# A change to a kernel

A Trainium2 kernel in raw Bass. Each change is traced through the code before it is run; then its result is given, and at the end why.

## The kernel

This version passes the check below. Parts that the changes do not touch are left out, as marked.

~~~python
from contextlib import ExitStack
import math
import concourse.bass as bass
from concourse import mybir
B, T, S, D, H = 32, 100, 722, 512, 16
HD = D // H
F = 1536
P = 128
KD = D // P
KF = F // P
N = B * T
GT = 640
NG = N // GT
TT = GT // P
HALF = GT // 2
HALF_P = P // 2
QUADS = H // 4
# ... lines 18 to 31 left out
def wait(eng, sem, value):
    if isinstance(value, int) and value <= 0:
        return
    eng.wait_ge(sem, value)
# ... lines 36 to 40 left out
def col(base, width):
    return slice(base, base + width) if isinstance(base, int) else bass.ds(base, width)
def products(pe, out, terms, chunks, lhs, rhs):
    last = None
    for k in range(chunks):
        for n, (a, b) in enumerate(terms):
            last = pe.matmul(out, lhs(a, k), rhs(b, k),
                             start=(k == 0 and n == 0), stop=(k == chunks - 1 and n == len(terms) - 1))
    return last
SPLIT = ((0, 0), (0, 1), (1, 0))
class Split:
    def __init__(self, sb, name, shape):
        self.parts = [sb(name + "_high", shape, F32R), sb(name + "_low", shape, F32R)]
    def __getitem__(self, part):
        return self.parts[part]
def split_weights(raws, targets, staging, sem_loaded, sem_high, sem_low, present=0):
# ... lines 57 to 59 left out
    def load(sp, which=every):
        for n in which:
            wait(sp, sem_high, KD * (n - 1))
            wait(sp, sem_low, KD * (n - 1))
            sp.dma_start(staging[n % 2], raws[n]).then_inc(sem_loaded[n % 2], 16)
    def high(act, which=every, chunks=range(KD)):
        for n in which:
            for k in chunks:
                wait(act, sem_loaded[n % 2], loaded(n))
                act.activation(targets[n][0][:, k, :], staging[n % 2][:, k, :], ACT.Copy).then_inc(sem_high, 1)
    def low(dve, which=every, chunks=range(KD)):
        for n in which:
            for k in chunks:
                wait(dve, sem_high, KD * n + k + 1)
                wait(dve, sem_loaded[n % 2], loaded(n))
# ... lines 75 to 81 stand in the diff
    UNITS = 2 * HALVES + TT
    TOTAL = NG * UNITS
# ... lines 84 to 87 left out
    BLOCKS = P // 32
# ... lines 89 to 92 left out
    with ExitStack() as ctx, ExitStack() as of_attention, ExitStack() as of_units, ExitStack() as of_outputs:
        def sb(name, shape, dt=F32):
            return of_attention.enter_context(nc.sbuf_tensor("A_" + name, shape, dt))
        def right(held, name, shape, dt=F32):
            return held.enter_context(nc.sbuf_tensor(name, shape, dt, side="right"))
        def unit_sb(name, shape, dt=F32):
            return right(of_units, "A_" + name, shape, dt)
        def out_sb(name, shape, dt=F32):
            return right(of_outputs, "C_" + name, shape, dt)
        def psum(name):
            return ctx.enter_context(nc.psum_tensor("A_" + name, [P, 512], F32))
# ... lines 104 to 107 left out
        W = [Split(unit_sb, n, [P, KD, D]) for n in ("wq", "wk", "wv")]
# ... lines 109 to 111 left out
        qk_out = [[unit_sb(f"{n}_out{h}", [P, KD, HALF]) for h in range(2)] for n in "qk"]
# ... lines 113 to 119 left out
        vs = [sb(f"v{i}", [T, D]) for i in range(3)]
        e = [sb(f"e{i}", [P, H, P]) for i in range(2)]
        turned = sb("turned", [P, BLOCKS, H, 32])
        pT = [wv_raw[:, :, :].rearrange("p k n -> p (k n)").rearrange("p (a h r) -> p a h r", a=BLOCKS, r=32),
              sb("pT", [P, BLOCKS, H, 32])]
        neg_max = sb("neg_max", [T, 2, H])
        rowsum, inv = sb("rowsum", [T, 2, HH]), sb("inv", [T, 2, HH])
        oo = [sb(f"o{i}", [P, QUADS, T]) for i in range(2)]
        ps_s = ctx.enter_context(nc.psum_tensor("A_ps_s", [P, 4, 512], F32))
# ... lines 129 to 136 left out
        w_high, w_low, rows_loaded = sem("A_w_high"), sem("A_w_low"), sem("A_rows_loaded")
# ... lines 138 to 146 stand in the diff
        turn_done, pv_done, o_done = (sem("A_" + n) for n in ("turn_done", "pv_done", "o_done"))
        moved, diag_done, cleared = sem("A_moved"), sem("A_diag_done"), sem("A_cleared")
        o_stored = [sem("A_o_stored0"), sem("A_o_stored1")]
        a_freed, b_freed = sem("A_freed"), sem("B_freed")
        ARGS = 2 + H
        def block_of(r):
            h = 0 if r < HALVES else 1
            r -= 0 if h == 0 else HALVES + 2
            return r // KD, r % KD, h
        def units_before(s):
            return min(TOTAL, BEFORE + -(-TOTAL * s // B))
        def slot(s, i):
            first, last = units_before(s), units_before(s + 1)
            return range(min(first + i, last), min(first + i + 1, last) if i < 3 else last)
# ... lines 161 to 166 stand in the diff
            assert units_before(s) > last_unit(s)
            assert units_before(s + 1) > UNITS * g + V_UNIT[r // P]
        bo_b, bq_c = out_sb("bo_b", [P, D]), out_sb("bq_c", [P, KD])
        oraw, os = out_sb("oraw", [P, KD, GT]), Split(out_sb, "o", [P, KD, GT])
# ... lines 171 to 173 left out
        mv = [out_sb(f"mv{i}", [P, 2]) for i in range(2)]
# ... lines 175 to 185 stand in the diff
        ctx0 = Split(lambda n, shape, dt: nc.alloc_sbuf_tensor_at(n, shape, dt, offset=ctx_at + (n[-3:] == "low") * 4 * KD * S),
                     "D_ctx0", [P, KD, S])
        ctx0_raw = [staging[k // 2][:, :, :].rearrange("p k n -> p (k n)")[:, k % 2 * S:(k % 2 + 1) * S] for k in range(KD)]
# ... lines 189 to 205 left out
        assert KD <= NG - 1
        with nc.Block() as block:
            c_load, c_high, c_low = split_weights([r.rearrange("(k p) n -> p k n", p=P) for r in raws], norm_w + cross,
                                                  [t[:, :, :] for t in staging], w_loaded_c, w_high_c, w_low_c, present=2)
# ... lines 210 to 216 stand in the diff
                        sp.wait_ge(first_low, KD)
                    sp.dma_start(xraw[:, :, :], x_cols[:, :, col(g * GT, GT)]).then_inc(x_loaded, 16)
                def store_unit(u):
                    g, r = divmod(u, UNITS)
                    if r in V_UNIT:
# ... lines 222 to 239 stand in the diff
                    sp.wait_ge(v_stored[n % V_RING], 16 * (n // V_RING + 1))
                    sp.dma_start(vs[b % 3][:, :], v_d[col(b * T, T), :]).then_inc(v_loaded[b % 3], 16)
                def move(b):
                    sp.wait_ge(turn_done, 2 * (b + 1))
                    wait(sp, pv_done, b - 1)
                    if b == 0:
                        sp.wait_ge(cleared, 4)
                    for d in range(1, BLOCKS):
                        for a in range(d, BLOCKS):
                            j = a - d
                            sp.dma_start(pT[b % 2][32 * j:32 * (j + 1), a, :, :],
# ... lines 251 to 257 stand in the diff
                      .then_inc(o_loaded, 16)
                def load_x1(g):
                    wait(sp, r_done, TT * g)
                    sp.dma_start(xb[:, :, :], x[col(g * GT, GT), :].rearrange("(i p) n -> p i n", p=P))\
# ... lines 262 to 271 left out
                def load_ints(g):
                    for j, w in enumerate((w_gate, w_up, w_down)):
                        wait(sp, biggest_done, 3 * (g - 1) + j + 1)
                        if j < 2:
                            src, dst = w[col(g * P, P), :], ints[j][:, :]
                        else:
                            src = w[col(g * (KF // KD * P), KF // KD * P), :].rearrange("(a p) n -> p a n", p=P)
                            dst = ints[j][:, :].rearrange("p (a n) -> p a n", n=D)
# ... lines 280 to 301 left out
                def first_outputs(i):
                    sp.dma_start(oraw[:, :, i * P:(i + 1) * P],
                                 o_d.rearrange("(k p) t -> p k t", p=P)[:, :, i * P:(i + 1) * P]).then_inc(o_loaded, 16)
# ... lines 305 to 307 left out
                for s in range(B + 3):
# ... lines 309 to 311 left out
                    while asked < B and (asked <= s or asked == s + 1 and s > 0 and last_unit(asked) < units_before(s - 1)):
                        load_qk(asked)
                        asked += 1
# ... lines 315 to 318 left out
                    if s >= 4:
# ... lines 320 to 330 stand in the diff
                        first_outputs(0)
# ... lines 332 to 335 left out
                    if s == LAST_UNITS + 3:
                        sp.dma_start(bo_b[:, :], bo.rearrange("(a n) -> a n", a=1).broadcast_to([P, D]))\
                          .then_inc(b_loaded, 16)
                        sp.dma_start(bq_c[:, :], bq).then_inc(b_loaded, 16)
# ... lines 340 to 371 left out
            def _(pool):
# ... lines 373 to 377 left out
                def split_x(g, k):
                    if k == 0:
                        wait(pool, unit_done, UNITS * (g - 1))
                        pool.wait_ge(x_loaded, 16 * g)
                    pool.tensor_copy(xs[g % 2][0][:, k, :], xraw[:, k, :]).then_inc(x_high, 1)
                    pool.wait_ge(x_high, 2 + KD * (g - 1) + k)
                    pool.tensor_tensor(xs[g % 2][1][:, k, :], xraw[:, k, :], xs[g % 2][0][:, k, :].bitcast(F32),
                                       ALU.subtract).then_inc(x_low, 1)
# ... lines 386 to 390 left out
                def copy_diagonal(b, splits):
# ... lines 392 to 395 left out
                    for a in range(BLOCKS):
                        rows = slice(32 * a, 32 * (a + 1))
                        pool.tensor_copy(pT[b % 2][rows, a, :, :], turned[rows, a, :, :]).then_inc(diag_done, 1)
                    pool.wait_ge(diag_done, BLOCKS * (b + 1))
                def add_bias(g, i):
                    if i == 0:
# ... lines 402 to 407 stand in the diff
                pool.tensor_copy(xs[0][0][:, :, second], xraw[:, :, second]).then_inc(x_high, 1)
# ... lines 409 to 424 stand in the diff
                    if s >= 2:
# ... lines 426 to 429 left out
                    for g in range(2, NG):
# ... lines 431 to 451 left out
            def _(act):
                def high_w(n, k):
# ... lines 454 to 460 left out
                    act.activation(W[n][0][:, k, :], raw[:, k, :], ACT.Copy).then_inc(w_high, 1)
# ... lines 462 to 468 left out
                def take_unit(u):
                    g, r = divmod(u, UNITS)
                    act.wait_ge(unit_done, u + 1)
                    if r in V_UNIT:
                        n = TT * g + V_UNIT.index(r)
                        wait(act, v_stored[n % V_RING], 16 * (n // V_RING))
# ... lines 475 to 482 stand in the diff
                    wait(act, inv_done, 2 * (b - 1) + half + 1)
# ... lines 484 to 488 left out
                def take_result(b):
                    act.wait_ge(pv_done, b + 1)
                    wait(act, o_stored[b % 2], 16 * (b // 2))
                    act.activation(oo[b % 2][:, :, :], ps_o[:, :].rearrange("p (m t) -> p m t", m=QUADS)[:, :, 0:T],
                                   ACT.Copy).then_inc(o_done, 1)
                def high_o(g, i):
# ... lines 495 to 497 left out
                    act.activation(os[0][:, :, cols], oraw[:, :, cols], ACT.Copy).then_inc(o_high, 1)
# ... lines 499 to 727 left out
            def _(pe):
                def unit(u):
# ... lines 730 to 738 left out
                    if r in V_UNIT:
                        i = V_UNIT.index(r)
                        pe.wait_ge(w_low, 3 * KD)
                        products(pe, out[:, 0:D], SPLIT, KD,
                                 lambda a, k: x[a][:, k, i * P:(i + 1) * P],
                                 lambda a, k: W[2][a][:, k, :]).then_inc(unit_done, 1)
                        return
                    which, m, h = block_of(r)
                    pe.wait_ge(w_low, KD * which + m + 1 if which == 0 else 2 * KD)
                    products(pe, out[:, 0:HALF], SPLIT, KD,
# ... lines 749 to 755 stand in the diff
                            r = slice(HD * j, HD * (j + 1))
                            last = pe.matmul(ps_s[0:T, j, m * T:(m + 1) * T], qs[b % 2][r, m, :], ks[b % 2][r, m, :],
                                             start=True, stop=True, tile_position=(HD * j, 0))
                    last.then_inc(s_done, 1)
                def weighted_sum(b):
# ... lines 761 to 764 left out
                    for bank in range(QUADS):
                        for m in range(4):
                            c = (4 * m + bank) * HD
                            last = pe.matmul(ps_o[HD * m:HD * (m + 1), bank * P:(bank + 1) * P], vs[b % 3][:, c:c + HD],
                                             pT[b % 2][0:T, :, 4 * bank + m, :], start=True, stop=True, tile_position=(0, HD * m))
                    last.then_inc(pv_done, 1)
# ... lines 771 to 830 left out
def phase_cross_and_feed_forward(nc, sem, passed, ctxT, cq_d, held, bk, bv, o_d, x1_d, wo, bo, w_gate, w_up, w_down, biggest, out):
    ST = -(-S // P)
    LAST = S - (ST - 1) * P
    PARTS = 3
    PART = -(-S // PARTS)
    BANK_HALF = 256
    HALVES = ((0, 362), (362, S))
    PAIRS = H // 2
    KU = 2 * QUADS
# ... lines 840 to 845 stand in the diff
    QUERY_STEP = (2, 4, 6, 7)
# ... lines 847 to 855 left out
    with ExitStack() as ctx:
        W, ident, minus_half, biggest1, biggest_all, inexact, ctx0, q_stored = held
        every_weight = 2 * 2 * KD * D * 4
        one_ctx = 2 * KD * S * 4
        low = nc.sbuf_base - every_weight
        class Region:
            def __init__(self, start, end):
                self.at, self.end = start, end
            def __call__(self, name, shape, dt=F32):
                held = nc.alloc_sbuf_tensor_at(name, shape, dt, offset=self.at)
                self.at += -(-4 * math.prod(shape[1:]) // 32) * 32
                assert self.at <= self.end
                return held
        rest_size = 104512
        rest_at = (nc.sbuf_usable_end - rest_size) // 32 * 32
        inputs = Region(nc.sbuf_base, rest_at)
        even_at, odd_at = inputs.at, inputs.at + one_ctx
        inputs.at = odd_at
# ... lines 874 to 879 stand in the diff
        qs = rest("D_queries", [P, QUADS, BLOCKS, 32])
        vs = [rest("D_values0", [P, ST, D]), None]
        e = [rest(f"D_e{i}", [P, 2, ST * P]) for i in range(2)]
        turned = [rest(f"D_turned{i}", [P, BLOCKS, 4, RUN]) for i in range(2)]
        vs[1] = rest("D_values1", [P, ST, D])
        pT = [rest(f"D_pT{i}", [P, BLOCKS, 4, RUN]) for i in range(2)]
        oo = [rest(f"D_o{i}", [P, QUADS, T]) for i in range(2)]
# ... lines 887 to 906 left out
        first, odd = Region(low, even_at), Region(odd_at, raw_at)
# ... lines 908 to 920 left out
        with ExitStack() as of_attention:
            ps_s = of_attention.enter_context(nc.psum_tensor("D_ps_s", [P, 4 * PARTS * BANK_HALF], F32))
        of_head = ps_s[:, :].rearrange("p (h a c) -> p h a c", h=4, a=PARTS)
        def psum(name):
            return ctx.enter_context(nc.psum_tensor(name, [P, 512], F32))
# ... lines 926 to 929 left out
        ps_d, ps_y = psum("E_ps_d"), psum("E_ps_y")
# ... lines 931 to 936 stand in the diff
        left_bank = sem("D_left_bank")
# ... lines 938 to 944 left out
        def moved_count(quad):
# ... lines 946 to 957 stand in the diff
            for k in range(KD):
                if b > 0:
                    piece_at.setdefault(PAIRS * (b - 2) + PIECE_STEP[k], []).append((b, k))
        for s in unit_at:
            unit_at[s].sort()
        every_step = range(FIRST, STEPS + SUM_AFTER)
        turn, unit_count, before = {}, {}, []
        for s in every_step:
            for item in ([("o", sum_at[s], 0)] if sum_at.get(s, TAIL) < TAIL else []) + unit_at.get(s, []):
                turn[item] = len(before)
                before.append(item)
                if item[0] != "o":
                    unit_count[item] = len(unit_count) + 1
        def bank(*item):
            return ps_p[0] if item[0] == "o" and item[1] >= TAIL else ps_p[turn[item] % 2]
# ... lines 973 to 979 stand in the diff
                return
            kind, b, n = before[turn[item] - 2]
# ... lines 982 to 988 stand in the diff
        int_loaded = [sem(f"E_int_loaded{i}") for i in range(SLOTS)]
# ... lines 990 to 1024 left out
        def place(t, n):
            return t[n][:, :].rearrange("p (k n) -> p k n", n=FC if n < 2 * KD else D)
        with nc.Block() as block:
            @block.sync
            def _(sp):
                c_rows = ctxT.rearrange("b (k p) t -> b p k t", p=P)
                o_rows = o_d.rearrange("(m p) t -> p m t", p=P)
                q_rows = cq_d.rearrange("(m p) t -> p m t", p=P)
# ... lines 1033 to 1038 stand in the diff
                def store(b):
                    sp.wait_ge(o_done, QUADS * (b + 1))
                    sp.dma_start(o_rows[:, :, col(b * T, T)], oo[b % 2][:, :, :]).then_inc(stored[b % 2], 16)
# ... lines 1042 to 1050 left out
                def load_o(g):
                    if later(g):
                        sp.wait_ge(o_low, split_before(g))
                    sp.dma_start(oraw[:, :, :], eo_rows[:, :, col(g * GT, GT)]).then_inc(o_loaded, 16)
# ... lines 1055 to 1061 left out
                def store_out(g, i):
                    n = TT * g + i
                    sp.wait_ge(normed["b"], n + 1)
                    dst = out.rearrange("(t p) n -> t p n", p=P)
# ... lines 1066 to 1068 left out
                def load_first_outputs():
                    sp.wait_ge(u_done, max(unit_count[i] for i in unit_count if i[1] == B - 2))
                    sp.wait_ge(c_low, KD * B)
                    sp.dma_start(wo_raw[:, :, :], wo.rearrange("(k p) n -> p k n", p=P)).then_inc(wo_loaded, 16)
                    for par in range(2):
                        sp.wait_ge(stored[par], 16 * (GT * 2 // T // 2 + 1))
                    sp.dma_start(acts_raw[:, :, :], eo_rows[:, :, 0:GT]).then_inc(o_loaded, 16)
                def load_weights(n):
                    wait(sp, int_done, n - SLOTS + 1)
                    sp.dma_start(place(w_int, n), piece(n)).then_inc(int_loaded[n % SLOTS], 16)
# ... lines 1079 to 1082 left out
                sp.wait_ge(q_stored, 64 * NG)
# ... lines 1084 to 1089 stand in the diff
                        move(QUADS * b - 1)
# ... lines 1091 to 1094 left out
                    if b > 0:
# ... lines 1096 to 1101 stand in the diff
                        load_ctx(b + 2, 3)
                    move(QUADS * b + 2)
                last = QUADS * B - 1
                move(last - 4)
                sp.dma_start(bo_b[:, :], bo.rearrange("(a n) -> a n", a=1).broadcast_to([P, D])).then_inc(bo_loaded, 16)
                for i in range(TT):
                    sp.dma_start(first_x1[i][:, :], x1_d[col(i * P, P), :]).then_inc(x1_loaded[i % 2], 16)
# ... lines 1109 to 1111 left out
                sp.wait_ge(u_done, len(unit_count))
# ... lines 1113 to 1140 left out
            def _(pool):
# ... lines 1142 to 1151 left out
                def split_piece(b, k):
                    if k == 0:
                        wait(pool, u_done, max((unit_count[i] for i in unit_count if i[1] == b - 2), default=0))
                    wait_apart(pool, c_loaded[k % 2], 32 * (b - 1) + 16 * (k // 2) + 16, passed)
                    pool.tensor_copy(cs[b % 2][0][:, k, :], craw[k % 2][:, :]).then_inc(c_high, 1)
# ... lines 1157 to 1162 stand in the diff
                        pool.wait_ge(x1_loaded[i % 2], 16 * slot_count(g, i) + 16)
# ... lines 1164 to 1172 left out
                def low_h(g):
                    for u in range(HU):
# ... lines 1175 to 1182 left out
                        pool.tensor_tensor(hs[1][:, c, cols], gated[u % 2][:, :], hs[0][:, c, cols].bitcast(F32),
                                           ALU.subtract).then_inc(hl_done, 1)
                def low_of(target, source, sem_high, k, sem_low):
                    pool.wait_ge(sem_high, k + 1)
                    pool.tensor_tensor(target[1][:, k, :], source[:, k, :], target[0][:, k, :].bitcast(F32),
                                       ALU.subtract).then_inc(sem_low, 1)
                def body(g):
                    low_h(g)
                    for i in range(TT):
                        add_bias(g + 1, i)
# ... lines 1193 to 1203 stand in the diff
                for s in range(-PAIRS, MAIN):
                    if s >= 0:
                        normalise_first(s)
                    if s in queries_at:
# ... lines 1208 to 1213 stand in the diff
                pool.wait_ge(bo_loaded, 16)
# ... lines 1215 to 1232 left out
            def _(act):
                def take_keys(b, u):
                    m, (first, end) = u // 2, HALVES[u % 2]
                    act.wait_ge(u_done, unit_count["k", b, u])
                    wait(act, s_done, QUADS * (b - 1) + m + 1)
                    act.activation(ks[:, m, first:end], bank("k", b, u)[:, 0:end - first], ACT.Identity,
                                   bias=bk_c[:, m:m + 1]).then_inc(k_done, 1)
                def take_values(b, i):
                    rows = P if i < ST - 1 else LAST
                    act.wait_ge(u_done, unit_count["v", b, i])
# ... lines 1243 to 1248 stand in the diff
                    act.activation(e[n // 2 % 2][:, n % 2, 0:PARTS * PART].rearrange("p (a c) -> p a c", a=PARTS),
                                   parts_of(n), ACT.Exp, bias=neg_max[:, n % 4:n % 4 + 1],
                                   accum_out=rowsum[:, n % 4:n % 4 + 1]).then_inc(exp_done, 1)
                def normalise_second(s):
                    act.wait_ge(inv_done, 2 * s + 2)
                    head = e[s % 2][:, 1, 0:S]
                    act.activation(head, head, ACT.Copy, scale=inv[:, 2 * (s % 2) + 1:2 * (s % 2) + 2])\
                       .then_inc(norm_done[1], 1)
                def move_diagonal(s):
# ... lines 1258 to 1260 left out
                    for a in ((0, 2), (1, 3))[s % 2]:
                        rows = slice(32 * a, 32 * (a + 1))
                        act.dma_start(pT[quad % 2][rows, a, :, :], turned[quad % 2][rows, a, :, :])\
# ... lines 1264 to 1270 stand in the diff
                        move_diagonal(s)
# ... lines 1272 to 1362 left out
            def _(dve):
# ... lines 1364 to 1380 left out
                def take_result(quad):
                    b, m = quad // QUADS, quad % QUADS
                    dve.wait_ge(pv_done, quad + 1)
                    if m == 0:
# ... lines 1385 to 1395 stand in the diff
                    maximum(2 * s)
                    maximum(2 * s + 1)
                def rest_of_step(s):
                    if s in sum_at:
                        take_result(sum_at[s])
# ... lines 1401 to 1405 left out
                def step(s):
# ... lines 1407 to 1506 left out
            def _(pe):
                def keys_unit(b, u):
                    m, (first, end) = u // 2, HALVES[u % 2]
                    if u == 0:
                        pe.wait_ge(c_low, KD * (b + 1))
                    wait_bank(pe, "k", b, u)
                    products(pe, bank("k", b, u)[:, 0:end - first], SPLIT, KD,
                             lambda a, k: W[0][a][:, k, m * P:(m + 1) * P],
                             lambda a, k: cs[b % 2][a][:, k, first:end]).then_inc(u_done, 1)
# ... lines 1516 to 1528 stand in the diff
                    def part(j, a):
                        first, end = a * PART, min(a * PART + PART, S)
                        rows = slice(HD * j, HD * (j + 1))
                        return pe.matmul(of_head[:, j, a, 0:end - first],
                                         qs[rows, m, :, :].rearrange("p a q -> p (a q)"), ks[rows, m, first:end],
# ... lines 1534 to 1544 left out
                def weighted_sum(quad):
# ... lines 1546 to 1558 stand in the diff
                last = QUADS * B - 1
                def project_o(g, i):
# ... lines 1561 to 1563 left out
                    elif i == 0:
# ... lines 1565 to 1571 stand in the diff
                             lambda a, k: wos[a][:, k, :]).then_inc(y_done, 1)
                def transpose_x2(g, i):
# ... lines 1574 to 1576 left out
                    for k in range(KD):
                        last = pe.transpose(ps_t[i % 2][:, k * P:(k + 1) * P], x2[:, i, k * P:(k + 1) * P],
                                            ident[:, :])
                    last.then_inc(t_done, 1)
                def feed_forward(w, view):
                    both = ((0, 0), (0, 1))
                    def gate_and_up(g):
                        for u in range(HU):
# ... lines 1585 to 1593 left out
                            for ps, which in ((ps_g, 0), (ps_u, 1)):
                                last = products(pe, ps[u % 2][:, 0:HALF], both, KD,
# ... lines 1596 to 1656 left out
def build_decoder(nc, x, xT, ctxT, a_wq, a_wk, a_wv, a_wo, a_bo, a_w, a_v,
                  x_wq, x_bq, x_wk, x_bk, x_wv, x_bv, x_wo, x_bo, w_gate, w_up, w_down, out):
    with ExitStack() as ctx:
        def sem(name):
            return ctx.enter_context(nc.semaphore(name))
# ... lines 1662 to 1675 stand in the diff
def kernel(x, ctx_1024, L0_attn_Wq, L0_attn_Wk, L0_attn_Wv, L0_attn_Wo, L0_attn_bo, L0_attn_w, L0_attn_v,
# ... lines 1677 to 1705 left out
~~~

## The check

Each version is built for the chip and then run in the instruction-level simulator with its race detector on. The run must end, and the outputs must be finite and agree with the reference within bounds. A version can fail by a data race, a semaphore race, a deadlock, NaN or inf, wrong values, a read of memory that it has not written, or a refusal by the build. The simulator fills memory that was never written with NaN and refuses most reads of bytes that still belong to an earlier tile. The race detector takes semaphore waits and drains, with what follows from them, as order. Queue order serves between TensorE's matmuls and transposes, except in the row-tile case below; on another engine it does not order a compute instruction's write after an earlier compute instruction's read, whatever the distance. It also counts as data races, when nothing orders them, two engines on one PSUM bank and 32-partition quadrant, reads included; two matmuls from different row tiles of one tiling mode into one bank and quadrant; and two Pool instructions in which different Q7 cores both read or both write the same 16 partitions, the cores being counted from each operand's start partition. A wait on an engine's compute instruction covers its earlier compute instructions. Most reads of SBUF or PSUM bytes last written under another tensor's name are refused, padding included.

## Change 1, to the kernel above

~~~diff
--- before.py
+++ after.py
@@ -75,7 +75,7 @@
                 dve.tensor_tensor(targets[n][1][:, k, :], staging[n % 2][:, k, :],
                                   targets[n][0][:, k, :].bitcast(F32), ALU.subtract).then_inc(sem_low, 1)
     return load, high, low
-def phase_self_attention(nc, sem, passed, xT, wq, wk, wv, w, v, q_d, k_d, v_d, o_d, x, bo, bq, x1_d, cq_d, raws, cross_w,
+def phase_self_attention(nc, sem, passed, xT, wq, wk, wv, w, v, v_d, o_d, x, bo, bq, x1_d, cq_d, raws, cross_w,
                          w_gate, w_up, w_down, biggest, ctxT):
     next_w = raws[0:2]
     HALVES = 2 * KD
@@ -138,9 +138,8 @@
         next_loaded, consts = sem("A_next_loaded"), sem("A_consts")
         arg_done, arg_exp, rhat_step, rhat_done = (sem("A_" + n) for n in ("arg_done", "arg_exp", "rhat_step", "rhat_done"))
         unit_done, unit_out = sem("A_unit_done"), sem("A_unit_out")
-        qk_stored = [[sem(f"A_{n}_stored{h}") for h in range(2)] for n in "qk"]
         v_stored = [sem(f"A_v_stored{i}") for i in range(V_RING)]
-        qk_loaded = [sem("A_qk_loaded0"), sem("A_qk_loaded1")]
+        qk_loaded = [sem(f"A_qk_loaded{i}") for i in range(4)]
         v_loaded = [sem(f"A_v_loaded{i}") for i in range(3)]
         s_done, rel_done, max_done = (sem("A_" + n) for n in ("s_done", "rel_done", "max_done"))
         exp_done, inv_done, norm_done = (sem("A_" + n) for n in ("exp_done", "inv_done", "norm_done"))
@@ -161,6 +160,12 @@
         def last_unit(b):
             g, r = divmod(b * T + T - 1, GT)
             return UNITS * g + (HALVES - 1 if r < HALF else 2 * HALVES + 1)
+        def pieces(b):
+            first, end = b * T // HALF, (b * T + T - 1) // HALF
+            cuts = [b * T] + [HALF * end] * (end - first) + [b * T + T]
+            return [(c // HALF % 2, c % HALF, c - b * T, d - c) for c, d in zip(cuts, cuts[1:])]
+        def qk_count(b):
+            return 16 * sum(2 * len(pieces(c)) for c in range(b % 4, b + 1, 4))
         assert units_before(LAST_UNITS) < units_before(LAST_UNITS + 1) == TOTAL
         for s in range(B):
             g, r = divmod(s * T + T - 1, GT)
@@ -175,11 +180,11 @@
         var_eps = [out_sb(f"var_eps{i}", [P, 1]) for i in range(2)]
         rstd = [out_sb(f"rstd{i}", [P, 1]) for i in range(2)]
         x1 = out_sb("x1", [P, TT, D])
+        norm_w = [Split(lambda n, shape, dt: right(of_outputs, n, shape, dt), n, [P, KD, D]) for n in ("self_wo", "cross_wq")]
         x1s = Split(out_sb, "x1s", [P, KD, GT])
         qo = out_sb("qo", [P, KD, GT])
         ints = [out_sb(f"ints{j}", [P, F], I32) for j in range(3)]
         piece_max = out_sb("piece_max", [P, 3])
-        norm_w = [Split(lambda n, shape, dt: right(of_outputs, n, shape, dt), n, [P, KD, D]) for n in ("self_wo", "cross_wq")]
         of_attention.close()
         cross = [Split(cross_w, n, [P, KD, D]) for n in ("cross_wk", "cross_wv")]
         ctx_at = nc.sbuf_base
@@ -210,7 +215,7 @@
             @block.sync
             def _(sp):
                 x_cols = xT.rearrange("(k p) t -> p k t", p=P)
-                tiled = [d.rearrange("(m p) t -> p m t", p=P) for d in (q_d, k_d, o_d)]
+                o_tiled = o_d.rearrange("(m p) t -> p m t", p=P)
                 def load_x(g):
                     sp.wait_ge(x_low, 1 + KD * (g - 1))
                     if g == 1:
@@ -222,18 +227,13 @@
                         n = TT * g + V_UNIT.index(r)
                         sp.wait_ge(unit_out, u + 1)
                         sp.dma_start(v_d[col(n * P, P), :], v_out[n % V_RING][:, :]).then_inc(v_stored[n % V_RING], 16)
-                        return
-                    which, m, h = block_of(r)
-                    if m == KD - 1:
-                        sp.wait_ge(unit_out, u + 1)
-                        sp.dma_start(tiled[which][:, :, col(g * GT + h * HALF, HALF)], qk_out[which][h][:, :, :])\
-                          .then_inc(qk_stored[which][h], 16)
                 def load_qk(b):
-                    g, r = divmod(b * T + T - 1, GT)
                     wait(sp, s_done, b - 1)
+                    sp.wait_ge(unit_out, last_unit(b) + 1)
                     for which, dst in ((0, qs), (1, ks)):
-                        sp.wait_ge(qk_stored[which][r // HALF], 16 * (g + 1))
-                        sp.dma_start(dst[b % 2][:, :, :], tiled[which][:, :, col(b * T, T)]).then_inc(qk_loaded[b % 2], 16)
+                        for h, c, first, size in pieces(b):
+                            sp.dma_start(dst[b % 2][:, :, first:first + size], qk_out[which][h][:, :, c:c + size])\
+                              .then_inc(qk_loaded[b % 4], 16)
                 def load_v(b):
                     n = (b * T + T - 1) // P
                     wait(sp, pv_done, b - 2)
@@ -251,7 +251,7 @@
                                          turned[32 * a:32 * (a + 1), j, :, :]).then_inc(moved, 16)
                 def store_o(b):
                     sp.wait_ge(o_done, b + 1)
-                    sp.dma_start(tiled[2][:, :, col(b * T, T)], oo[b % 2][:, :, :]).then_inc(o_stored[b % 2], 16)
+                    sp.dma_start(o_tiled[:, :, col(b * T, T)], oo[b % 2][:, :, :]).then_inc(o_stored[b % 2], 16)
                 def load_o(g):
                     wait(sp, o_low, TT * g)
                     sp.dma_start(oraw[:, :, :], o_d.rearrange("(k p) t -> p k t", p=P)[:, :, col(g * GT, GT)])\
@@ -320,11 +320,11 @@
                         store_o(s - 4)
                     if 2 <= s < B + 2:
                         move(s - 2)
+                    if asked == s + 1 < B and last_unit(asked) < units_before(s + 1):
+                        load_qk(asked)
+                        asked += 1
                     if s == LAST_UNITS + 1:
                         sp.wait_ge(unit_done, TOTAL)
-                        for which in range(2):
-                            for h in range(2):
-                                sp.wait_ge(qk_stored[which][h], 16 * NG)
                         for i in range(V_RING):
                             sp.wait_ge(v_stored[i], 16 * ((TT * NG - i + V_RING - 1) // V_RING))
                         sp.sem_inc(a_freed, 1)
@@ -402,6 +402,9 @@
                         pool.wait_ge(xb_loaded, 16 * (g + TT))
                     pool.tensor_tensor(xb[:, i, :], xb[:, i, :], bo_b[:, :], ALU.add).then_inc(xb_done, 1)
                 pool.memset(minus_half[:, :], -0.5).then_inc(consts, 1)
+                for tile in e:
+                    pool.memset(tile[:, :, :], 0.0).then_inc(cleared, 1)
+                pool.memset(pT[1][:, :, :, :], 0.0).then_inc(cleared, 1)
                 second = slice(HALF, GT)
                 pool.wait_ge(first_loaded[1], 16)
                 pool.wait_ge(w_low, KD)
@@ -409,16 +412,13 @@
                 pool.wait_ge(x_high, 1)
                 pool.tensor_tensor(xs[0][1][:, :, second], xraw[:, :, second], xs[0][0][:, :, second].bitcast(F32),
                                    ALU.subtract).then_inc(x_low, 1)
-                for k in range(KD):
+                for k in range(KD - 1):
                     split_x(1, k)
-                for tile in e:
-                    pool.memset(tile[:, :, :], 0.0).then_inc(cleared, 1)
-                pool.memset(pT[1][:, :, :, :], 0.0).then_inc(cleared, 1)
-                pool.wait_ge(w_low, 3 * KD)
-                pool.memset(pT[0], 0.0).then_inc(cleared, 1)
                 pool.wait_ge(rhat_step, 2 * QUADS + 1)
                 pool.affine_select(out=rhat[:, :, :], in_=rhat[:, :, :], compare_op=ALU.is_ge, fill=-MASK,
                                    base=0, pattern=[[0, H], [-1, T]], channel_multiplier=1).then_inc(rhat_done, 1)
+                split_x(1, KD - 1)
+                pool.memset(pT[0], 0.0).then_inc(cleared, 1)
                 pool.wait_ge(cleared, 4)
                 splits = 1 + KD
                 for s in range(1, B + 2):
@@ -475,8 +475,9 @@
                         act.activation(v_out[n % V_RING][:, :], ps_u[u % 3][:, 0:D], ACT.Copy).then_inc(unit_out, 1)
                         return
                     which, m, h = block_of(r)
-                    if m == 0:
-                        wait(act, qk_stored[which][h], 16 * g)
+                    if m == 0 and g > 0:
+                        b = (HALF * (2 * g - 1 + h) - 1) // T
+                        act.wait_ge(qk_loaded[b % 4], qk_count(b))
                     act.activation(qk_out[which][h][:, m, :], ps_u[u % 3][:, 0:HALF], ACT.Copy).then_inc(unit_out, 1)
                 def exps(b, half):
                     act.wait_ge(max_done, 2 * b + half + 1)
@@ -749,7 +750,7 @@
                              lambda a, k: W[which][a][:, k, m * P:(m + 1) * P],
                              lambda a, k: x[a][:, k, h * HALF:(h + 1) * HALF]).then_inc(unit_done, 1)
                 def scores(b):
-                    pe.wait_ge(qk_loaded[b % 2], 32 * (b // 2 + 1))
+                    pe.wait_ge(qk_loaded[b % 4], qk_count(b))
                     wait(pe, rel_done, b)
                     for m in range(QUADS):
                         for j in range(4):
@@ -840,6 +841,11 @@
     BLOCKS = P // 32
     QB = T // BLOCKS
     RUN = ST * 32
+    FOURS = (B - 2) // 4
+    FOURTH_V_STEP = (5, 7, 8, 9, 11)
+    TAIL_STEP = (-2, 1, 2, 3, 6, 6, 9, 9)
+    FULL = S - LAST
+    THIRD = 32
     STEPS = PAIRS * B
     SUM_AFTER = 6
     V_STEP = (5, 6, 7, 9, 10, 11)
@@ -874,6 +880,9 @@
         cs = [ctx0, Split(inputs, "D_ctx1", [P, KD, S])]
         raw_at = inputs.at
         craw = [inputs(f"D_craw{i}", [P, S]) for i in range(2)]
+        tails_raw = inputs("D_tails_raw", [P, KD, 3 * P])
+        tails = Split(inputs, "D_tails", [P, KD, 3 * P])
+        fourth = [inputs(f"D_values_fourth{i}", [P, D]) for i in range(2)]
         rest = Region(rest_at, nc.sbuf_usable_end)
         ks = rest("D_keys", [P, QUADS, S])
         qraw = rest("D_qraw", [P, QUADS, T])
@@ -931,6 +940,8 @@
         b_loaded, consts = sem("D_b_loaded"), sem("D_consts")
         c_loaded = [sem("D_c_loaded0"), sem("D_c_loaded1")]
         c_high, c_low = sem("D_c_high"), sem("D_c_low")
+        t_loaded, t_high, t_low = sem("D_t_loaded"), sem("D_t_high"), sem("D_t_low")
+        t_clear = sem("D_t_clear")
         q_loaded, q_done = sem("D_q_loaded"), sem("D_q_done")
         u_done, k_done, v_done = sem("D_u_done"), sem("D_k_done"), sem("D_v_done")
         s_done, max_done, exp_done = sem("D_s_done"), sem("D_max_done"), sem("D_exp_done")
@@ -946,12 +957,25 @@
             return 16 * BLOCKS * BLOCKS * (quad // QUADS + 1)
         def moved_sem(quad):
             return moved[quad % QUADS]
-        unit_at, sum_at, piece_at, queries_at = {}, {}, {}, {}
+        def of_four(b):
+            return (b - 2) // 4, (b - 2) % 4 if 2 <= b < 4 * FOURS + 2 else None
+        def is_fourth(b):
+            return of_four(b)[1] == 3
+        def shares(b):
+            return of_four(b)[1] in (0, 1, 2)
+        def values_taken(b, n=None):
+            taken = sum(ST + shares(a) - is_fourth(a) for a in range(b))
+            return taken + (0 if n is None else n + 1 + (shares(b) and n == ST - 1))
+        unit_at, sum_at, piece_at, queries_at, tail_at = {}, {}, {}, {}, {}
+        for q in range(FOURS):
+            for i in range(2 * KD):
+                tail_at.setdefault(PAIRS * (4 * q + 1) + TAIL_STEP[i], []).append((q, i // 2, i % 2))
         for b in range(B):
             for u in range(KU):
                 unit_at.setdefault(PAIRS * (b - 1) + u + 2, []).append(("k", b, u))
-            for i in range(ST):
-                unit_at.setdefault(PAIRS * (b - 1) + V_STEP[i], []).append(("v", b, i))
+            for i in range(ST - is_fourth(b)):
+                step = FOURTH_V_STEP[i] if is_fourth(b) else V_STEP[i]
+                unit_at.setdefault(PAIRS * (b - 1) + step, []).append(("v", b, i))
             for m in range(QUADS):
                 sum_at[PAIRS * b + 2 * m + SUM_AFTER] = QUADS * b + m
                 queries_at[PAIRS * (b - 1) + QUERY_STEP[m]] = (b, m)
@@ -973,7 +997,7 @@
         def wait_bank(pe, *item):
             if item[0] == "o" and item[1] >= TAIL:
                 pe.wait_ge(k_done, KU * B)
-                pe.wait_ge(v_done, ST * B)
+                pe.wait_ge(v_done, values_taken(B))
                 pe.wait_ge(o_done, item[1])
                 return
             if turn[item] < 2:
@@ -982,7 +1006,7 @@
             if kind == "k":
                 pe.wait_ge(k_done, KU * b + n + 1)
             elif kind == "v":
-                pe.wait_ge(v_done, ST * b + n + 1)
+                pe.wait_ge(v_done, values_taken(b, n))
             else:
                 pe.wait_ge(o_done, b + 1)
         wo_loaded, wo_high, wo_low = sem("E_wo_loaded"), sem("E_wo_high"), sem("E_wo_low")
@@ -1033,6 +1057,15 @@
                 def load_ctx(b, k):
                     wait(sp, c_low, KD * b + k - 1)
                     sp.dma_start(craw[k % 2][:, :], c_rows[b, :, k, :]).then_inc(c_loaded[k % 2], 16)
+                def load_tails(q):
+                    wait(sp, t_low, KD * q)
+                    for i in range(3):
+                        sp.dma_start(tails_raw[:, :, i * P:i * P + LAST], c_rows[4 * q + 2 + i, :, :, FULL:S])\
+                          .then_inc(t_loaded, 16)
+                    for i in range(3):
+                        first, end = FULL + THIRD * i, min(FULL + THIRD * (i + 1), S)
+                        sp.dma_start(tails_raw[:, :, (i + 1) * P - THIRD:(i + 1) * P - THIRD + end - first],
+                                     c_rows[4 * q + 5, :, :, first:end]).then_inc(t_loaded, 16)
                 def load_q(b):
                     wait(sp, q_done, QUADS * b)
                     sp.dma_start(qraw[:, :, :], q_rows[:, :, col(b * T, T)]).then_inc(q_loaded, 16)
@@ -1084,6 +1117,8 @@
                 load_q(0)
                 load_ctx(1, 2)
                 load_ctx(1, 3)
+                sp.wait_ge(t_clear, 1)
+                load_tails(0)
                 for b in range(B - 1):
                     load_q(b + 1)
                     if b > 0:
@@ -1096,6 +1131,8 @@
                         store(b - 1)
                     if b + 2 == B:
                         load_first_outputs()
+                    if b % 4 == 3 and (b + 1) // 4 < FOURS:
+                        load_tails((b + 1) // 4)
                     move(QUADS * b + 1)
                     if b + 2 < B:
                         load_ctx(b + 2, 2)
@@ -1157,6 +1194,16 @@
                     pool.wait_ge(c_high, KD * b + k + 1)
                     pool.tensor_tensor(cs[b % 2][1][:, k, :], craw[k % 2][:, :],
                                        cs[b % 2][0][:, k, :].bitcast(F32), ALU.subtract).then_inc(c_low, 1)
+                def split_tails(q, k, low):
+                    if k == 0 and not low:
+                        wait(pool, u_done, unit_count["v", 4 * q, ST - 1] if q else 0)
+                        pool.wait_ge(t_loaded, 96 * (q + 1))
+                    if not low:
+                        pool.tensor_copy(tails[0][:, k, :], tails_raw[:, k, :]).then_inc(t_high, 1)
+                    else:
+                        pool.wait_ge(t_high, KD * q + k + 1)
+                        pool.tensor_tensor(tails[1][:, k, :], tails_raw[:, k, :], tails[0][:, k, :].bitcast(F32),
+                                           ALU.subtract).then_inc(t_low, 1)
                 last = QUADS * B - 1
                 def add_bias(g, i):
                     if later(g):
@@ -1193,11 +1240,13 @@
                         rstd_of("b", TT * g + i)
                         rstd_of("a", TT * (g + 1) + i)
                 pool.wait_ge(q_stored, 64 * NG)
+                pool.memset(tails_raw[:, :, :], 0.0).then_inc(t_clear, 1)
                 for i in range(2):
+                    pool.memset(fourth[i][:, :], 0.0).then_inc(consts, 1)
                     pool.memset(e[i][:, :, S:ST * P], 0.0).then_inc(consts, 1)
                     pool.memset(vs[i][:, ST - 1, :], 0.0).then_inc(consts, 1)
                 pool.memset(qs[:, :, :, :], 0.0).then_inc(consts, 1)
-                pool.wait_ge(consts, 6)
+                pool.wait_ge(consts, 8)
                 pool.wait_ge(all_max, 1)
                 pool.partition_all_reduce(biggest_all[:, :], biggest1[:, :], P, bass.bass_isa.ReduceOp.max)\
                     .then_inc(all_max, 1)
@@ -1208,6 +1257,8 @@
                         block_queries(*queries_at[s])
                     for b, k in piece_at.get(s, []):
                         split_piece(b, k)
+                    for q, k, low in tail_at.get(s, []):
+                        split_tails(q, k, low)
                     if s >= MAIN - 2:
                         for k in range(2):
                             low_of(acts, acts_raw, o_high, 2 * (s - MAIN + 2) + k, o_low)
@@ -1243,6 +1294,12 @@
                     if i == 0:
                         wait(act, pv_done, QUADS * (b - 1))
                     act.activation(vs[b % 2][0:rows, i, :], bank("v", b, i)[0:rows, 0:D], ACT.Copy).then_inc(v_done, 1)
+                    if shares(b) and i == ST - 1:
+                        q, j = of_four(b)
+                        first = THIRD * j
+                        size = min(THIRD, LAST - first)
+                        act.activation(fourth[q % 2][first:first + size, :],
+                                       bank("v", b, i)[P - THIRD:P - THIRD + size, 0:D], ACT.Copy).then_inc(v_done, 1)
                 def exps(n):
                     act.wait_ge(max_done, 2 * (n // 2) + 2)
                     wait(act, turn_done, 2 * (n // 2) - 2)
@@ -1264,7 +1321,7 @@
                            .then_inc(moved_sem(quad), 16)
                 act.sem_inc(c_high, KD)
                 act.wait_ge(q_stored, 64 * NG)
-                act.wait_ge(consts, 6)
+                act.wait_ge(consts, 8)
                 act.wait_ge(b_loaded, 32)
                 def step(s):
                     if s >= STEPS:
@@ -1385,11 +1442,11 @@
                         wait(dve, stored[b % 2], 16 * (b // 2))
                     dve.tensor_scalar(oo[b % 2][:, m, :], bank("o", quad, 0)[:, 0:T], bv_c[:, m:m + 1], None, ALU.add)\
                        .then_inc(o_done, 1)
+                dve.sem_inc(c_low, KD)
                 dve.tensor_reduce(biggest1[:, :], biggest[:, :], AX.X, ALU.max).then_inc(all_max, 1)
                 dve.memset(of_head[:, :, PARTS - 1, PART - 1:PART], FAR).then_inc(consts, 1)
-                dve.sem_inc(c_low, KD)
                 dve.wait_ge(b_loaded, 32)
-                dve.wait_ge(consts, 6)
+                dve.wait_ge(consts, 8)
                 dve.wait_ge(all_max, 2)
                 dve.tensor_scalar(inexact[:, :], biggest_all[:, :], EXACT, None, ALU.is_gt).then_inc(flagged, 1)
                 def maxima(s):
@@ -1516,13 +1573,20 @@
                 def values_unit(b, i):
                     rows = P if i < ST - 1 else LAST
                     wait_bank(pe, "v", b, i)
+                    if shares(b) and i == ST - 1:
+                        pe.wait_ge(t_low, KD * (of_four(b)[0] + 1))
+                        place = slice(of_four(b)[1] * P, of_four(b)[1] * P + P)
+                        products(pe, bank("v", b, i)[:, 0:D], SPLIT, KD,
+                                 lambda a, k: tails[a][:, k, place],
+                                 lambda a, k: W[1][a][:, k, :]).then_inc(u_done, 1)
+                        return
                     products(pe, bank("v", b, i)[0:rows, 0:D], SPLIT, KD,
                              lambda a, k: cs[b % 2][a][:, k, i * P:i * P + rows],
                              lambda a, k: W[1][a][:, k, :]).then_inc(u_done, 1)
                 def scores(quad):
                     b, m = quad // QUADS, quad % QUADS
                     if quad == 0:
-                        pe.wait_ge(consts, 6)
+                        pe.wait_ge(consts, 8)
                     pe.wait_ge(q_done, quad + 1)
                     pe.wait_ge(k_done, KU * b + 2 * m + 2)
                     wait(pe, exp_done, 4 * quad)
@@ -1546,13 +1610,14 @@
                     b, m = quad // QUADS, quad % QUADS
                     pe.wait_ge(moved_sem(quad), moved_count(quad))
                     if m == 0:
-                        pe.wait_ge(v_done, ST * (b + 1))
+                        pe.wait_ge(v_done, values_taken(b + 1))
                     wait_bank(pe, "o", quad, 0)
                     out = bank("o", quad, 0)
                     for i in range(ST):
+                        values = fourth[of_four(b)[0] % 2] if is_fourth(b) and i == ST - 1 else vs[b % 2][:, i, :]
                         for j in range(4):
                             c = m * P + j * HD
-                            last = pe.matmul(out[HD * j:HD * (j + 1), 0:T], vs[b % 2][:, i, c:c + HD],
+                            last = pe.matmul(out[HD * j:HD * (j + 1), 0:T], values[:, c:c + HD],
                                              pT[quad % 2][:, :, j, 32 * i:32 * i + QB],
                                              start=(i == 0), stop=(i == ST - 1), tile_position=(0, HD * j))
                     last.then_inc(pv_done, 1)
@@ -1565,7 +1630,7 @@
                         pe.wait_ge(o_low, KD)
                         pe.wait_ge(wo_low, KD)
                         pe.wait_ge(k_done, KU * B)
-                        pe.wait_ge(v_done, ST * B)
+                        pe.wait_ge(v_done, values_taken(B))
                         pe.wait_ge(o_done, TAIL)
                     wait(pe, sum_done["a"], n)
                     products(pe, ps_y[:, :], SPLIT, KD, lambda a, k: acts[a][:, k, i * P:(i + 1) * P],
@@ -1662,14 +1727,14 @@
         def dram(name, shape):
             return nc.dram_tensor(name, shape, F32, kind="Internal").ap()
         passed = sem("passed")
-        q_d, k_d, v_d = dram("self_q", [D, N]), dram("self_k", [D, N]), dram("self_v", [N, D])
+        v_d = dram("self_v", [N, D])
         o_d, x1_d = dram("self_o", [D, N]), dram("x1", [N, D])
         cq_d, co_d = dram("cross_q", [D, N]), dram("cross_o", [D, N])
         biggest = ctx.enter_context(nc.sbuf_tensor("biggest", [P, 3], F32))
         with ExitStack() as outer:
             def cross_w(name, shape, dt):
                 return outer.enter_context(nc.sbuf_tensor(name, shape, dt))
-            held = phase_self_attention(nc, sem, passed, xT, a_wq, a_wk, a_wv, a_w, a_v, q_d, k_d, v_d, o_d, x, a_bo,
+            held = phase_self_attention(nc, sem, passed, xT, a_wq, a_wk, a_wv, a_w, a_v, v_d, o_d, x, a_bo,
                                         x_bq, x1_d, cq_d, (a_wo, x_wq, x_wk, x_wv), cross_w, w_gate, w_up, w_down, biggest, ctxT)
             phase_cross_and_feed_forward(nc, sem, passed, ctxT, cq_d, held, x_bk, x_bv, co_d, x1_d, x_wo, x_bo,
                                          w_gate, w_up, w_down, biggest, out)
~~~

### Trace

1. Hunks in order.
 - `phase_self_attention`, `build_decoder`: `q_d`, `k_d` removed; `v_d`, `o_d` stay.
 - Semaphores: `qk_stored` gone; `qk_loaded` grows from 2 to 4.
 - `pieces`, `qk_count` are new.
 - `norm_w` is allocated before `x1s`, `qo`, `ints` on the right side.
 - SP: stores of q and k removed; `load_qk` copies `qk_out` to `qs`/`ks` in pieces; a second, later call is added; the `qk_stored` waits before `a_freed` are gone.
 - Pool: the clears of `e` and pT[1] move forward, that of pT[0] comes later; `wait_ge(w_low, 3 * KD)` disappears; `split_x(1, KD - 1)` comes after `affine_select`.
 - Act, PE: waits on `qk_loaded[b % 4]`.
 - Cross phase: `tails_raw`, `tails`, `fourth`; semaphores `t_loaded`, `t_high`, `t_low`, `t_clear`; `values_taken` replaces `ST * b`; `consts` goes from 6 to 8; DVE's `c_low` increment comes earlier.

2. `pieces`, with HALF=320 and T=100. b=0 gives (0,0,0,100). b=3 has cuts 300, 320, 400, so (0,300,0,20) and (1,0,20,80). b=31 covers 3100..3199, in half 9, so h=1 and c=220..319. Each piece makes two DMAs, so b=3 adds 64, and `qk_count` sums `16 * 2 * len(pieces)` over the same residue mod 4. The numbers agree.

3. Can `qk_loaded[b % 4]` be met by the wrong DMAs? The Trainium skill warns that two DMAs in flight on one semaphore spoil intermediate values. Here the wait is for the full total. `load_qk(b+4)` first waits `s_done >= b+3`, and `scores(b)` had already waited for its own total. No later increment can mix into an unfinished count.

4. Does Act overwrite `qk_out` while a copy still reads it? For g=1, h=0, `b = (320*1 - 1)//100 = 3`, unit 21. For g=2, h=1, b=12, unit 52. For g=4, h=1, b=25, unit 94. Load 3 only needs `s_done >= 2`, that is, scores 0 and 1. The other order is `act.wait_ge(unit_done, u + 1)`: PE's unit is behind `scores(b-1)`, which waited for its copy, if the unit falls in a slot after those scores. The printed asserts require BEFORE of at least 10 (s=12 needs `BEFORE + 40 > 49`). With 10, `units_before(3)=20` and `units_before(4)=24`, so unit 21 is in slot 3; unit 31 is in slot 6 (30..32) for b=6; unit 73 is in slot 19 for b=19. Each slot is at or after b, so `scores(b-1)` precedes it. PE's exact step order and BEFORE are left out, so this closes only on that reading.

5. Does that Act wait deadlock? Load b needs `last_unit(b)`: 17 for b=3 against unit 21, 28 for b=6 against 31, 70 for b=19 against 73, 91 for b=25 against 94. All are earlier units, and the scores it waits for are b-2. The late call at s=2 asks for b=3, needing `unit_out >= 18`; with BEFORE of 10, units 17 to 19 are in slot 2, and unit 17 is not a V unit. At s=5, b=6 needs unit 28, in slot 5. No cycle appears.

6. `a_freed` no longer waits for q/k reads, and `qk_out` is in `of_units`, whose space the outputs reuse. With LAST_UNITS about 28, copies 30 and 31 can be unfinished. Reordering puts `norm_w` (32768 bytes, written early) ahead, leaving `x1s`, `qo` and `ints` for the deeper part, where `qk_out` seems to lie below the 49152 bytes of W and the x tiles. `x1s` and `qo` come from projections that PE issues after the scores. The position of `load_ints` and some sizes are left out, so a residual doubt stays.

7. Pool's clears. `cleared` gets e0, e1, pT[1], pT[0]: still 4. pT[0] is `wv_raw`, read by Act's `high_w` and the low split. The removed `w_low` wait must follow from `rhat_step >= 2 * QUADS + 1`. If the engine doing the low split also raises `rhat_step` afterwards, a wait on it covers the earlier reads. Those producers are left out; the printed lines show no failure.

8. `split_x(1, 3)` waits `x_high >= 2 + 3`: 1 from the second-half copy plus 4 from the splits. It needs no unit count (`UNITS*0`), and pool order keeps k rising. Unit 21 is in slot 3, so the delay behind rhat cannot close a loop that is visible.

9. Tails layout: S=722, LAST=82, FULL=640, FOURS=7, batches 2..29. `tails_raw` block i takes 82 columns of batch 4q+2+i at 0..81 and 32, 32, 18 columns of batch 4q+5 at 96. Columns 82..95 and the last 14 come from the memset, ordered by `t_clear`. Six DMAs make 96, matching `96 * (q + 1)`. Reload waits `t_low >= KD*q`, covering the reads of raw.

10. Split timing: for q=0 the steps are 6,9,10,11,14,14,17,17; first use is v unit (2,5) at step 8+11=19. For q=1 the first is 38, waiting for `unit_count["v", 4, 5]` at step 35, the last reader of quartet 0. For q=6 it runs from 198 to 209, inside 256 steps. PE waits `t_low >= 4*(q+1)`. The order is sound.

11. Values: PE fills 128 rows of the bank; Act copies rows 0..81 to `vs` and rows 96.. to `fourth` at 0, 32, 64. Starts are multiples of 32 and sizes at most 32; the skill states no rule against the shift on ScalarE. Rows 82..127 stay at the zero memset. Rewriting `fourth[q % 2]` at b=4q+2 follows `pv_done >= QUADS*(b-1)`, past batch 4q-3, the older reader.

12. `v_done`: a sharing batch gives 7, a fourth 5, others 6, as in `values_taken`. The bank wait for its last unit counts n+2, so both Act reads precede the next PE write to the bank. Batch b's v units end at 8(b-1)+11, before b+1's start at 8(b-1)+13, so counts rise in order.

13. `consts`: Pool 2*3+1=7 plus DVE 1 makes 8 on every waiter. DVE's `c_low` increment now precedes `all_max`, which Pool awaits before adding its own.

14. Space: after the base, 23104+23104+5824+6144+12288+4096=74560. The printed tiles of the rest region sum to 104416, which leaves at least 96 bytes for what the left-out lines place there. If the usable end is about 212,800, `rest_at` is about 108,300, so the base may be about 33,700. Weights take 32768, an identity 512 and small tiles about 160: near 33440. It fits narrowly; the exact base is not printed.

15. No certain fault emerges. The riskiest access is Act's overwrite of `qk_out`, closed by `act.wait_ge(qk_loaded[b % 4], qk_count(b))` together with `unit_done`. Next are the pT[0] clear and the reuse under `a_freed`, whose deciding lines are unseen; a failure would most likely be a data race there. The forecast is a pass.

Verdict before the run: it passes the check (chance of passing: 73 in 100).

### Result

The version passed the check.

## Why change 1 passed

A near version read memory that it had not written, or went out of bounds:

~~~text
RuntimeError: Attempt to read data for sbuf tensor C_qo (id: 78) accessed memory that's potentially conflicting with
  - D_tails_raw_7934 (line 871, 
~~~

From that version to this one:

~~~diff
--- before.py
+++ after.py
@@ -1240,6 +1240,6 @@
                         rstd_of("b", TT * g + i)
                         rstd_of("a", TT * (g + 1) + i)
+                pool.wait_ge(q_stored, 64 * NG)
                 pool.memset(tails_raw[:, :, :], 0.0).then_inc(t_clear, 1)
-                pool.wait_ge(q_stored, 64 * NG)
                 for i in range(2):
                     pool.memset(fourth[i][:, :], 0.0).then_inc(consts, 1)
~~~

The easiest place to break is the new `pool.memset(tails_raw[:, :, :], 0.0).then_inc(t_clear, 1)`. `tails_raw` is placed by `Region` over bytes that the first phase used. The near version's message names such a pair: a read of `C_qo` met bytes potentially in conflict with `D_tails_raw`. `qo` is the first phase's `out_sb("qo", [P, KD, GT])`; the reader is likely the DMA that stores it to `cq_d`, which `q_stored` counts. That store's lines are left out.

In the passing version `pool.wait_ge(q_stored, 64 * NG)` stands before the memset, so Pool takes the bytes only after all the stores counted there (64 * 5 = 320) have landed. `sp.wait_ge(t_clear, 1)` then holds `load_tails(0)` behind the memset. The near version cleared first and waited second, so the bytes could belong to `D_tails_raw` while `C_qo` was still to be read, and the simulator refused that read. Only the order of those two lines differs.

The deciding rule comes from the check: most reads of bytes that another tile holds are refused. The DMA page of the Trainium skill adds that only the full completion count shows that a DMA has finished. The near version was not run on a chip.

The trace in hindsight. The forecast was right, but no step reached the line that matters. Step 9 ordered the memset against `load_tails` by `t_clear` and asked nothing about who held those bytes earlier. `q_stored` appears in no step. 

The pass settles for the simulator the narrow space sum of step 14, the `qk_out` overwrite of step 4, the reuse under `a_freed` of step 6 and the dropped `w_low` wait before the pT[0] clear of step 7. Steps 4, 6, 7 and 14 rested partly on left-out lines: BEFORE and PE's step order, the placement of outputs, the producers of `rhat_step`, and the exact base.

To carry over. When a change adds an early memset of a tile placed over an earlier phase's bytes, name the last reader of those bytes, its store DMA included, and check that the wait for its full completion count stands before the memset.
